# A change to a kernel

A Trainium2 kernel in Tile for eight cores. Each change is traced through the code before it is run; then its result is given, and at the end why.

## The inputs

From the reference program:

~~~python
kernel_name = 'mk_macaron_d1_jaxref_r8_3f96a9'
~~~

The reference program's inputs, by name, type and shape, before any split over the cores:

~~~text
L0_attn_x: bfloat16 [2, 1024, 128]
L0_attn_W_in: bfloat16 [128, 128]
L0_attn_W_k: bfloat16 [256, 128]
L0_attn_W_v: bfloat16 [256, 128]
L0_attn_W_q: bfloat16 [256, 128]
L0_attn_W_beta: bfloat16 [256, 128]
L0_attn_b_beta: bfloat16 [8, 32]
L0_attn_W_out: bfloat16 [128, 256]
L0_ffn_centroids: bfloat16 [64, 128]
L0_ffn_expert_biases: bfloat16 [64]
L0_ffn_Ws_up: bfloat16 [128, 64]
L0_ffn_Ws_down: bfloat16 [64, 128]
L0_ffn_W_up: bfloat16 [64, 128, 64]
L0_ffn_W_down: bfloat16 [64, 64, 128]
~~~

## The kernel

This version passes the check below.

~~~python
from concourse import mybir
import concourse.bass as bass
from concourse.masks import make_identity
F32 = mybir.dt.float32
BF = mybir.dt.bfloat16
AF = mybir.ActivationFunctionType
OP = mybir.AluOpType
AX = mybir.AxisListType
D = 128
E = 64
NP = E // 2
TOK = 256
W = 64
L = 32
C = TOK // L
T = TOK + W
NS = W + L
SEAM = 2.0 ** -7
def input_shard_spec():
    return {}
class Ctx:
    pass
def load_consts(g):
    nc, cp = g.nc, g.cp
    ins = g.ins
    g.identf = cp.tile([128, 128], F32, name="identf")
    make_identity(nc, g.identf[:])
    g.ident = cp.tile([128, 128], BF, name="ident")
    nc.vector.tensor_copy(g.ident[:], g.identf[:])
    g.junk = cp.tile([128, 1], F32, name="junk")
    g.eps = cp.tile([128, 1], F32, name="eps")
    nc.vector.memset(g.eps[:], 1e-5)
    preload(g, AF.Sqrt, g.eps)
def preload(g, func, after):
    g.nc.scalar.activation(g.junk[:1], after[:1, :1], func, scale=0.0)
def load_weights(g):
    nc, cp, ins = g.nc, g.cp, g.ins
    g.wup = cp.tile([128, E, 64], BF, name="wup")
    g.wdn = cp.tile([128, NP, D], BF, name="wdn")
    up = ins["L0_ffn_W_up"][:, :, :].rearrange("e d f -> d e f")
    dn = ins["L0_ffn_W_down"][:, :, :].rearrange("(p a) f d -> (a f) p d", a=2)
    g.cent = cp.tile([64, D], BF, name="cent")
    nc.scalar.dma_start(out=g.cent[:], in_=ins["L0_ffn_centroids"][:, :])
    g.brep = cp.tile([128, E], BF, name="brep")
    nc.scalar.dma_start(out=g.brep[:], in_=ins["L0_ffn_expert_biases"][:].unsqueeze(0).to_broadcast([128, E]))
    g.wsup = cp.tile([128, 128], BF, name="wsup")
    nc.gpsimd.memset(g.wsup[:, 64:], 0.0)
    nc.scalar.dma_start(out=g.wsup[:, :64], in_=ins["L0_ffn_Ws_up"][:, :])
    g.wsdn = cp.tile([128, D], BF, name="wsdn")
    nc.gpsimd.memset(g.wsdn[64:], 0.0)
    nc.scalar.dma_start(out=g.wsdn[:64], in_=ins["L0_ffn_Ws_down"][:, :])
    for eng, w, q in ((nc.sync, 0, 0), (nc.scalar, 0, 1), (nc.sync, 1, 0), (nc.sync, 0, 2), (nc.sync, 1, 1), (nc.sync, 0, 3),
                      (nc.sync, 1, 2), (nc.sync, 1, 3)):
        if w:
            eng.dma_start(out=g.wdn[:, 8 * q:8 * q + 8, :], in_=dn[:, 8 * q:8 * q + 8, :])
        else:
            eng.dma_start(out=g.wup[:, 16 * q:16 * q + 16, :], in_=up[:, 16 * q:16 * q + 16, :])
    g.wnat = {}
    for n, ch in (("W_in", 1), ("W_k", 2), ("W_q", 2), ("W_v", 2), ("W_beta", 2)):
        t = cp.tile([128, ch, D], BF, name="nat_" + n)
        nc.sync.dma_start(out=t[:], in_=ins["L0_attn_" + n][:, :].rearrange("(c p) d -> p c d", p=128))
        g.wnat[n] = t
    g.wonat = cp.tile([128, 256], BF, name="nat_wo")
    nc.sync.dma_start(out=g.wonat[:], in_=ins["L0_attn_W_out"][:, :])
    g.bb = cp.tile([1, 256], BF, name="bb")
    nc.sync.dma_start(out=g.bb[:], in_=ins["L0_attn_b_beta"][:, :].rearrange("h n -> (h n)").unsqueeze(0))
def build_consts(g):
    nc, cp = g.nc, g.cp
    t = cp.tile([128, 32], F32, name="irep0")
    nc.vector.tensor_reduce(t[:], g.identf[:].rearrange("p (u i) -> p i u", u=4), axis=AX.X, op=OP.add)
    g.irep = cp.tile([128, 4, 32], BF, name="irep")
    nc.vector.tensor_copy(g.irep[:], t[:].unsqueeze(1).to_broadcast([128, 4, 32]))
    t2 = cp.tile([128, 4], F32, name="cmask0")
    nc.vector.tensor_reduce(t2[:], g.identf[:].rearrange("p (a c x) -> p c a x", a=4, c=4), axis=AX.XY, op=OP.add)
    g.cmask = cp.tile([128, 4, 32], BF, name="cmask")
    nc.vector.tensor_copy(g.cmask[:], t2[:].unsqueeze(2).to_broadcast([128, 4, 32]))
    g.ksc = cp.tile([128, 1], F32, name="ksc")
    nc.vector.tensor_reduce(g.ksc[:], g.identf[:].rearrange("p (b x) -> p b x", x=8)[:, :, 0:4], axis=AX.XY, op=OP.add,
                            negate=True)
    g.kmask = cp.tile([128, 4, 32], BF, name="kmask")
    nc.vector.tensor_scalar(g.kmask[:], g.cmask[:], g.ksc[:], None, op0=OP.mult)
    g.bones = cp.tile([128, 128], BF, name="bones")
    nc.gpsimd.memset(g.bones[:], 0.0)
    for u in range(4):
        nc.gpsimd.memset(g.bones[32 * u:32 * u + 32, 32 * u:32 * u + 32], 1.0)
    g.bonesf = cp.tile([128, 128], F32, name="bonesf")
    nc.gpsimd.tensor_copy(g.bonesf[:], g.bones[:])
    g.onesf = cp.tile([128, 128], F32, name="onesf")
    nc.gpsimd.memset(g.onesf[:], 1.0)
    g.ones = cp.tile([1, 128], BF, name="ones")
    nc.gpsimd.memset(g.ones[:], 1.0)
    hmt = cp.tile([128, 8], F32, name="hmt")
    nc.gpsimd.memset(hmt[:], 1.0)
    nc.gpsimd.memset(hmt[:, 0:8:4], 0.0)
    g.hm = cp.tile([128, 1], F32, name="hm")
    pv = nc.gpsimd.partition_id()
    nc.gpsimd.tensor_copy(g.hm[:], hmt[:, bass.ds(pv, 1)])
    g.sel = cp.tile([128, E, 64], BF, name="sel")
    for e0 in range(0, E, 16):
        nc.gpsimd.tensor_copy(g.sel[:, e0:e0 + 16], g.ident[:, e0:e0 + 16].unsqueeze(2).to_broadcast([128, 16, 64]))
def alloc_scan(g):
    nc, cp = g.nc, g.cp
    NB, G = T // L, C // 2
    def zeroed(shape, name, eng):
        t = cp.tile(shape, BF, name=name)
        dims = "abcde"[:len(shape) - 1]
        eng.memset(t[:].rearrange("p %s -> p (%s)" % (" ".join(dims), " ".join(dims))).bitcast(F32), 0.0)
        return t
    g.KQ = zeroed([128, L, NB + 1, 2, 8], "KQ", nc.gpsimd)
    g.VT = zeroed([128, L, NB, 2, 8], "VT", nc.gpsimd)
    g.DR = [[zeroed([128, 128], "DR%d_%d" % (q, k), nc.gpsimd) for k in range(3)] for q in range(G)]
    g.DH = [zeroed([128, L + 1, 128], "DH%d" % q, nc.gpsimd) for q in range(G)]
    g.xstart = [cp.tile([128, 128], BF, name="xst%d" % q) for q in range(G)]
    g.xend = [cp.tile([128, 128], BF, name="xen%d" % q) for q in range(G)]
def transpose_weights(g, bank):
    nc, cp = g.nc, g.cp
    g.wT = {}
    for n in ("W_in", "W_k", "W_q", "W_v", "W_beta"):
        src = g.wnat[n]
        ch = src.shape[1]
        t = cp.tile([128, ch * 128], BF, name="T_" + n)
        p = bank(BF)
        for c in range(ch):
            nc.tensor.transpose(p[:, c * 128:c * 128 + 128], src[:, c, :], g.ident[:])
        nc.vector.tensor_copy(t[:], p[:, :ch * 128])
        g.wT[n] = t
    wrep = cp.tile([128, 4, 2, 2, 32], BF, name="wrep")
    for c in range(2):
        nc.gpsimd.tensor_copy(wrep[:, :, c], g.wonat[:].rearrange("p (h u i) -> p u h i", h=2, u=4))
    g.worep = cp.tile([128, 4, D], BF, name="worep")
    for h in range(0, 4, 2):
        p = bank(BF)
        for k in range(2):
            nc.tensor.transpose(p[:, k * 128:k * 128 + 128], wrep[:, h + k].rearrange("p c h i -> p (c h i)"), g.ident[:])
        nc.vector.tensor_copy(g.worep[:, h:h + 2, :].rearrange("p h d -> p (h d)"), p[:, :256])
def layernorm(g, sb, xt, sizes, outs):
    nc = g.nc
    k = len(sizes)
    mv = sb.tile([128, k, 2], F32, name="ln_mv", tag="ln_mv", bufs=1)
    rs = sb.tile([128, k], F32, name="ln_rs", tag="ln_rs", bufs=1)
    nc.vector.memset(mv[:], 1.0)
    for i, n in enumerate(sizes):
        st = sb.tile([128, 6], F32, name="ln_st")
        nc.vector.bn_stats(st[:n], xt[i][:n])
        nc.vector.bn_aggr(mv[:n, i, :], st[:n])
    nc.scalar.activation(rs[:], mv[:, :, 1], AF.Sqrt, bias=g.eps[:])
    preload(g, AF.Silu, rs)
    ri = sb.tile([128, k], F32, name="ln_ri", tag="ln_ri", bufs=1)
    nc.vector.reciprocal(ri[:], rs[:])
    for i, n in enumerate(sizes):
        nc.vector.tensor_scalar(outs[i][:n], xt[i][:n], mv[:n, i, 0:1], ri[:n, i:i + 1], op0=OP.subtract, op1=OP.mult)
def ffn(g, src, dst, sizes, tagp, then=None, mid=None, mid_at=20, w_bufs=3, ph_bufs=2):
    nc, tc = g.nc, g.tc
    offs = [sum(sizes[:i]) for i in range(len(sizes))]
    TT = sum(sizes)
    wide = len(sizes) > 2
    with tc.sbuf_pool(name=tagp + "sb", bufs=1) as sb1, tc.sbuf_pool(name=tagp + "wk", bufs=3) as sb, \
            tc.psum_pool(name=tagp + "py", bufs=1) as py, tc.psum_pool(name=tagp + "pw", bufs=1) as pw:
        def bank(dt=F32):
            return pw.tile([128, 512 if dt == F32 else 1024], dt, name="wb", tag="wb", bufs=w_bufs)
        xnT = sb1.tile([128, TT], BF, name="xnT")
        xnTf = sb1.tile([128, TT], F32, name="xnTf")
        cwT = sb1.tile([128, TT], BF, name="cwT")
        nc.gpsimd.memset(cwT[64:128], 0.0)
        xns = [sb1.tile([128, D], F32, name="xn%d" % i) for i in range(len(sizes))]
        layernorm(g, sb, src, sizes, xns)
        for i, n in enumerate(sizes):
            o = offs[i]
            pt = bank()
            nc.tensor.transpose(pt[:, :n], xns[i][:n], g.identf[:n, :n])
            nc.vector.tensor_copy(xnTf[:, o:o + n], pt[:, :n])
            nc.scalar.copy(xnT[:, o:o + n], pt[:, :n])
        pas = []
        for i, n in enumerate(sizes):
            pa = bank()
            nc.tensor.matmul(pa[:n, :E], lhsT=xnTf[:, offs[i]:offs[i] + n], rhs=g.centT[:], start=True, stop=True)
            pas.append(pa)
        bis, ths = [], []
        for i, n in enumerate(sizes):
            bi = sb.tile([128, E], F32, name="bi")
            nc.vector.tensor_tensor(bi[:n], pas[i][:n, :E], g.brep[:n], op=OP.add)
            th = sb.tile([128, E], F32, name="th")
            nc.scalar.activation(th[:n], pas[i][:n, :E], AF.Tanh, scale=0.5)
            bis.append(bi)
            ths.append(th)
        m8s = [sb.tile([128, 8], F32, name="m8") for _ in sizes]
        for i, n in enumerate(sizes):
            nc.vector.max(m8s[i][:n], bis[i][:n])
        rps = [sb.tile([128, E], F32, name="rp") for _ in sizes]
        for i, n in enumerate(sizes):
            nc.vector.match_replace(out=rps[i][:n], in_to_replace=m8s[i][:n], in_values=bis[i][:n], imm_value=-3.0e38)
        mks = [sb.tile([128, E], F32, name="mk") for _ in sizes]
        for i, n in enumerate(sizes):
            nc.vector.tensor_tensor(mks[i][:n], rps[i][:n], bis[i][:n], op=OP.not_equal)
        w2s = [sb.tile([128, E], F32, name="w2") for _ in sizes]
        s2 = sb.tile([128, len(sizes)], F32, name="s2", bufs=1)
        nc.gpsimd.memset(s2[:], 1.0)
        for i, n in enumerate(sizes):
            nc.vector.scalar_tensor_tensor(w2s[i][:n], ths[i][:n], 1.0, mks[i][:n], op0=OP.add, op1=OP.mult, accum_out=s2[:n, i:i + 1])
        r2 = sb.tile([128, len(sizes)], F32, name="r2", bufs=1)
        nc.vector.tensor_scalar(r2[:], s2[:], 2e-8, None, op0=OP.add)
        nc.vector.reciprocal(r2[:], r2[:])
        for i, n in enumerate(sizes):
            cw = sb.tile([128, E], BF, name="cw")
            nc.vector.tensor_scalar(cw[:n], w2s[i][:n], r2[:n, i:i + 1], None, op0=OP.mult)
            pc = bank(BF)
            nc.tensor.transpose(pc[:64, :n], cw[:n], g.ident[:n, :n])
            nc.vector.tensor_copy(cwT[:64, offs[i]:offs[i] + n], pc[:64, :n])
        if wide:
            yT = py.tile([128, TT], F32, name="yT")
        else:
            ys = [py.tile([128, D], F32, name="y%d" % i) for i in range(len(sizes))]
        def down(w, hw, start, stop):
            if wide:
                nc.tensor.matmul(yT[:], lhsT=w, rhs=hw[:], start=start, stop=stop)
            else:
                for i, n in enumerate(sizes):
                    nc.tensor.matmul(ys[i][:n], lhsT=hw[:, offs[i]:offs[i] + n], rhs=w, start=start, stop=stop)
        with tc.psum_pool(name=tagp + "ph", bufs=ph_bufs) as p1:
            for p in range(-1, NP):
                if mid and p == mid_at:
                    mid(bank)
                ph = p1.tile([128, TT], F32, name="ph", tag="ph")
                up = g.wsup[:] if p < 0 else g.wup[:, 2 * p:2 * p + 2, :].rearrange("d a f -> d (a f)")
                nc.tensor.matmul(ph[:], lhsT=up, rhs=xnT[:], start=True, stop=True)
                h = sb1.tile([128, TT], BF, name="h%d" % p)
                nc.scalar.activation(h[:], ph[:], AF.Silu)
                if p < 0:
                    down(g.wsdn[:], h, True, False)
                    continue
                pcw = bank()[:, :TT]
                nc.tensor.matmul(pcw, lhsT=g.sel[:, 2 * p:2 * p + 2, :].rearrange("k a f -> k (a f)"), rhs=cwT[:],
                                 start=True, stop=True)
                if p % 2:
                    cwb = sb.tile([128, TT], BF, name="cwb")
                    nc.scalar.copy(cwb[:], pcw)
                    pcw = cwb[:]
                hw = sb.tile([128, TT], BF, name="hw")
                nc.vector.tensor_tensor(hw[:], h[:], pcw, op=OP.mult)
                down(g.wdn[:, p, :], hw, False, p == NP - 1)
            if then:
                preload(g, then, h)
        for i, n in enumerate(sizes):
            if wide:
                o = offs[i]
                ysb = sb.tile([128, 128], F32, name="ysb")
                nc.scalar.copy(ysb[:, :n], yT[:, o:o + n])
                y = bank()[:, :D]
                nc.tensor.transpose(y[:n], ysb[:, :n], g.identf[:])
            else:
                y = ys[i]
            nc.vector.scalar_tensor_tensor(dst[i][:n], y[:n], 0.5, src[i][:n], op0=OP.mult, op1=OP.add)
def attention(g, xt, sizes):
    nc, tc = g.nc, g.tc
    offs = [sum(sizes[:i]) for i in range(len(sizes))]
    NB = T // L
    G = C // 2
    with tc.sbuf_pool(name="at", bufs=1) as a1, tc.sbuf_pool(name="atw", bufs=2) as aw:
        KQ, VT, DH, DR = g.KQ, g.VT, g.DH, g.DR
        brep = a1.tile([128, L, NB, 64], BF, name="betarep")
        KN2 = a1.tile([128, NS, 128], BF, name="KN2")
        xnT = a1.tile([128, T], BF, name="axnT")
        xpT = a1.tile([128, 1 + T + L - 1], BF, name="axpT")
        xps = a1.tile([128, L, NB], BF, name="axps")
        nc.gpsimd.memset(xpT[:], 0.0)
        xp = xpT[:, 1:1 + T]
        bd = nc.dram_tensor("beta_d", [4, T, 64], BF)
        with tc.psum_pool(name="ap0", bufs=8) as p0:
            def bank(dt=F32):
                return p0.tile([128, 512 if dt == F32 else 1024], dt, name="bk", tag="bk")
            xns = [aw.tile([128, D], BF, name="axn%d" % i, bufs=1) for i in range(len(sizes))]
            layernorm(g, aw, xt, sizes, xns)
            px = bank()
            for i, n in enumerate(sizes):
                o = offs[i]
                pt = bank(BF)
                nc.tensor.transpose(pt[:, :n], xns[i][:n], g.ident[:n, :n])
                nc.vector.tensor_copy(xnT[:, o:o + n] if i == 0 else xnT[:, W + i - 1:T:2], pt[:, :n])
            nc.tensor.matmul(px[:, :T], lhsT=g.wT["W_in"][:], rhs=xnT[:], start=True, stop=True)
            nc.scalar.activation(xp[:, :W], px[:, :W], AF.Silu, scale=g.hm[:])
            nc.scalar.activation(xp[:, W:], px[:, W:T], AF.Silu)
            nc.vector.tensor_copy(xps[:].rearrange("p s b -> p b s"), xp.rearrange("p (b s) -> p b s", s=L))
            cs = [slice(hh * 128, hh * 128 + 128) for hh in range(2)]
            ss = aw.tile([128, 3, 8], F32, name="ss", bufs=1)
            nc.gpsimd.memset(ss[:], 1.0)
            pk = [bank() for _ in sizes]
            kt = [aw.tile([128, 256], BF, name="kt%d" % i, bufs=1) for i in range(len(sizes))]
            for i, n in enumerate(sizes):
                nc.tensor.matmul(pk[i][:n, :256], lhsT=xp[:, offs[i]:offs[i] + n], rhs=g.wT["W_k"][:], start=True, stop=True)
                sq = aw.tile([128, 256], F32, name="sq", bufs=3)
                nc.scalar.activation(sq[:n], pk[i][:n, :256], AF.Square)
                nc.vector.tensor_reduce(ss[:n, i, :], sq[:n].rearrange("p (h j) -> p h j", h=8), axis=AX.X, op=OP.add)
            xf = xps[:].rearrange("p s b -> p (s b)")
            tbs = []
            for o in range(0, T, 128):
                n = min(128, T - o)
                pb = bank()
                nc.tensor.matmul(pb[:n, :256], lhsT=g.ones[:, :n], rhs=g.bb[:], start=True, stop=False)
                nc.tensor.matmul(pb[:n, :256], lhsT=xf[:, o:o + n], rhs=g.wT["W_beta"][:], start=False, stop=True)
                tb = aw.tile([128, 256], F32, name="tb", bufs=3)
                nc.scalar.activation(tb[:n], pb[:n, :256], AF.Tanh, scale=0.5)
                bt = aw.tile([128, 4, 2, 32], BF, name="bt", bufs=3)
                nc.vector.tensor_scalar(bt[:n].rearrange("p u h i -> p h u i"), tb[:n].rearrange("p (h u i) -> p h u i", h=2, u=4),
                                        0.5, 0.5, op0=OP.mult, op1=OP.add)
                nc.sync.dma_start(out=bd[:, o:o + n, :].rearrange("u t x -> t u x"), in_=bt[:n].rearrange("p u h i -> p u (h i)"))
                bl = brep[:].rearrange("p s b x -> p (s b) x")
                for lo, hi in ((0, 40), (40, 128)) if o == 0 else ((o, o + n),):
                    for u in range(0, 4, 4):
                        src = bd[:, lo:hi, :].rearrange("u t x -> u (t x)").unsqueeze(1).to_broadcast([4, 32, (hi - lo) * 64])
                        nc.sync.dma_start(out=bl[:, lo:hi, :].rearrange("p t x -> p (t x)"), in_=src)
            preload(g, AF.Sqrt, tb)
            rn = aw.tile([128, 3, 8], F32, name="rn", bufs=1)
            nc.scalar.activation(rn[:], ss[:], AF.Sqrt)
            preload(g, AF.Silu, rn[:, 0])
            ra = aw.tile([128, 3, 8], F32, name="ra", bufs=1)
            nc.vector.tensor_scalar(ra[:], rn[:], -1.0, -1e-6, op0=OP.mult, op1=OP.add)
            nc.vector.reciprocal(ra[:], ra[:])
            pkT = [bank(BF) for _ in range(2)]
            for i, n in enumerate(sizes):
                nc.vector.tensor_tensor(kt[i][:n].rearrange("p (h j) -> p h j", h=8), pk[i][:n, :256].rearrange("p (h j) -> p h j", h=8),
                                        ra[:n, i, :].unsqueeze(2).to_broadcast([n, 8, 32]), op=OP.mult)
                for hh in range(2):
                    nc.tensor.transpose(pkT[hh][:, offs[i]:offs[i] + n], kt[i][:n, cs[hh]], g.ident[:n, :n])
            def blocks(dst, src, nb, act):
                for u in range(4):
                    r = slice(32 * u, 32 * u + 32)
                    (nc.scalar.copy if act else nc.vector.tensor_copy)(
                        dst(u)[r].rearrange("p s b -> p b s"), src[r, :nb * L].rearrange("p (b s) -> p b s", s=L))
            for hh in range(2):
                pv = bank()
                nc.tensor.matmul(pv[:, :T], lhsT=g.wT["W_v"][:, cs[hh]], rhs=xp, start=True, stop=True)
                blocks(lambda u: VT[:, :, :, hh, u], pv, NB, hh)
            for hh in range(2):
                pq = bank()
                nc.tensor.matmul(pq[:, :T + L], lhsT=g.wT["W_q"][:, cs[hh]], rhs=xpT[:], start=True, stop=True)
                blocks(lambda u: KQ[:, :, :, hh, 4 + u], pq, NB + 1, True)
            for hh in range(2):
                blocks(lambda u: KQ[:, :, 0:NB, hh, u], pkT[hh], NB, False)
        cell = a1.tile([128, 2, 4, C, L], BF, name="cell")
        xstart, xend = g.xstart, g.xend
        with tc.psum_pool(name="pu", bufs=1) as pu, tc.psum_pool(name="pr", bufs=3) as pr, \
                tc.psum_pool(name="pm", bufs=1) as pm, tc.sbuf_pool(name="xs", bufs=2) as xs:
            def window(t, s):
                b, r = divmod(s, L)
                return t[:, r, b:b + C, :, :].rearrange("p c h x -> p (c h x)")
            def kn_transpose(s0, n):
                pk = pm.tile([128, n, 128], BF, name="pkn", tag="pm")
                for s in range(s0, s0 + n):
                    nc.tensor.transpose(pk[:, s - s0, :], window(KQ, s), g.ident[:])
                return s0, n, pk
            def kn_evacuate(s0, n, pk):
                if s0 < W:
                    nc.scalar.copy(KN2[:, s0:s0 + n, :], pk[:])
                else:
                    nc.scalar.activation(KN2[:, s0:s0 + n, :], pk[:], AF.Copy, scale=g.ksc[:])
            def cell_tile():
                return pm.tile([128, 8, C, 2, 4], F32, name="pto", tag="pm")
            def cell_mm(pt, s0, lo, hi):
                for s in range(s0 + lo, s0 + hi):
                    for q in range(G):
                        idq = g.ident[:, 32 * q:32 * q + 32].rearrange("p (a x) -> p a x", x=8)[:, :, 4:8]
                        nc.tensor.matmul(pt[:, s - s0, 2 * q:2 * q + 2].rearrange("p c h u -> p (c h u)"),
                                         lhsT=DH[q][:, s + 1, :], rhs=idq, start=True, stop=True)
            def cell_act(s0, n, pt):
                sil = aw.tile([128, n, C, 2, 4], BF, name="sil")
                nc.scalar.activation(sil[:].rearrange("p s c h u -> p (s c h u)"), pt[:].rearrange("p s c h u -> p (s c h u)"), AF.Silu)
                for hh in range(2):
                    nc.vector.tensor_tensor(cell[:, hh, :, :, s0:s0 + n].rearrange("p u c s -> p s c u"),
                                            pt[:, :, :, hh, :], sil[:, :, :, hh, :], op=OP.mult)
            X = []
            for q in range(G):
                x0 = xs.tile([128, 128], BF, name="X%d" % q)
                nc.vector.memset(x0[:], 0.0)
                X.append(x0)
            AHEAD, cells, done = 8, {}, (0, 0)
            for s0 in range(0, AHEAD, 4):
                kn_evacuate(*kn_transpose(s0, 4))
            Rt, bst, dlt = {}, {}, {}
            def v_mm(s, q):
                R = pr.tile([128, 128], F32, name="R", tag="R")
                Rt[s, q] = R
                if s < NS:
                    nc.tensor.matmul(R[:], lhsT=window(VT, s), rhs=g.irep[:].rearrange("p c i -> p (c i)"),
                                     start=True, stop=False)
            def front(s, q):
                rows = slice(32 * q, 32 * q + 32)
                R = Rt.pop((s, q))
                nc.tensor.matmul(R[:], lhsT=window(KQ, s), rhs=X[q][:], start=s == NS, stop=True)
                if s < NS:
                    bs = xs.tile([128, 2, 64], BF, name="bs%d" % q)
                    b, r = divmod(s, L)
                    (nc.gpsimd if q % 2 == 0 else nc.vector).tensor_tensor(
                        bs[:], X[q][:].rearrange("p (c x) -> p c x", c=2), brep[:, r, b + 2 * q:b + 2 * q + 2, :], op=OP.mult)
                    bst[s, q] = bs
                dl = DH[q][:, s - W, :] if s >= W else DR[q][s % 3][:]
                nc.vector.tensor_tensor(dl[rows], R[rows, :], (g.cmask if s >= W else g.kmask)[rows].rearrange("p c i -> p (c i)"), op=OP.mult)
                dlt[s, q] = dl
            Ut = {}
            def back_b(s, q):
                if s == NS:
                    return
                bs = bst.pop((s, q))
                U = pu.tile([128, 128], F32, name="U%d" % q)
                nc.tensor.matmul(U[:], lhsT=g.ident[:], rhs=bs[:].rearrange("p c x -> p (c x)"), start=True, stop=False)
                Ut[s, q] = U
            def back(s, q):
                dl = dlt.pop((s, q))
                if s == NS:
                    return
                U = Ut.pop((s, q))
                nc.tensor.matmul(U[:], lhsT=KN2[:, s, :], rhs=dl, start=False, stop=True)
                xn = xstart[q] if s == W - 1 else xend[q] if s == NS - 1 else xs.tile([128, 128], BF, name="X%d" % q)
                nc.scalar.activation(xn[:], U[:], AF.Tanh)
                X[q] = xn
            ticks = [(s, q) for s in range(NS + 1) for q in range(G)]
            with tc.manual_schedule(engines={mybir.EngineType.PE, mybir.EngineType.DVE, mybir.EngineType.Activation,
                                             mybir.EngineType.Pool}):
                v_mm(*ticks[0])
                for n in range(len(ticks) + 2):
                    q = n % G
                    prev = ticks[n - 2] if n >= 2 else None
                    if q == 0 and n < len(ticks):
                        front(*ticks[n])
                    if prev:
                        back_b(*prev)
                    kn = q == 3 and n // G + AHEAD < NS
                    if kn:
                        kn = kn_transpose(n // G + AHEAD, 1)
                    if prev and q >= 2:
                        back(*prev)
                    if kn:
                        kn_evacuate(*kn)
                    if q > 0 and n < len(ticks):
                        front(*ticks[n])
                    if prev and q < 2:
                        back(*prev)
                    if n + 1 < len(ticks):
                        v_mm(*ticks[n + 1])
                    m = n - G * (NS - AHEAD + 1)
                    if m >= 0 and m % 2 == 0:
                        blk, part = divmod(m // 2, 8)
                        if 8 * blk + part + W < n // G - 1:
                            if part == 0:
                                cells[blk] = cell_tile()
                            cell_mm(cells[blk], 8 * blk, part, part + 1)
                            done = blk, part + 1
                            if part == 7:
                                cell_act(8 * blk, 8, cells[blk])
            blk, part = done
            while blk < L // 8:
                if part == 0:
                    cells[blk] = cell_tile()
                if part < 8:
                    cell_mm(cells[blk], 8 * blk, part, 8)
                    cell_act(8 * blk, 8, cells[blk])
                blk, part = blk + 1, 0
        with tc.psum_pool(name="pyo", bufs=1) as pyo:
            for tt in range(2):
                yo = pyo.tile([128, D], F32, name="yo%d" % tt)
                for h in range(8):
                    hh, u = divmod(h, 4)
                    nc.tensor.matmul(yo[:], lhsT=cell[:, hh, u].rearrange("p c s -> p (c s)")[:, tt:TOK:2],
                                     rhs=g.worep[:, u, :], start=h == 0, stop=h == 7)
                nc.vector.tensor_tensor(xt[1 + tt][:], xt[1 + tt][:], yo[:], op=OP.add)
def seam_errors(g, ends):
    nc, sb = g.nc, g.cp
    gp = nc.gpsimd
    end = sb.tile([128, 8, 64], F32, name="end")
    dif = sb.tile([128, 8, 64], F32, name="dif")
    pp = gp.partition_id()
    for q in range(4):
        n = 2 if q < 3 else 1
        gp.tensor_copy(end[:, 2 * q + 1:2 * q + 1 + n, :].rearrange("p a f -> p (a f)"), g.xend[q][:, :64 * n])
    gp.tensor_scalar(end[:, 0], ends[:, bass.ds((pp + 7) % 8, 1), :].rearrange("p a f -> p (a f)"), g.hm[:], None, op0=OP.mult)
    for q in range(4):
        gp.tensor_tensor(dif[:, 2 * q:2 * q + 2].rearrange("p a f -> p (a f)"), g.xstart[q][:],
                         end[:, 2 * q:2 * q + 2].rearrange("p a f -> p (a f)"), op=OP.subtract)
    gp.tensor_tensor(dif[:], dif[:], dif[:], op=OP.mult)
    gp.tensor_scalar(end[:], end[:], SEAM, None, op0=OP.mult)
    gp.tensor_tensor(end[:], end[:], end[:], op=OP.mult)
    gp.tensor_tensor(dif[:], dif[:], end[:], op=OP.subtract)
    v = dif[:].rearrange("p c (h i) -> p (c h) i", h=2)
    k = 16
    while k:
        gp.tensor_tensor(v[:, :, 0:k], v[:, :, 0:k], v[:, :, k:2 * k], op=OP.add)
        k //= 2
    return v[:, :, 0]
def seam_flag(g, bank, dsum, flag):
    nc, sb = g.nc, g.cp
    pe = bank()
    nc.tensor.matmul(pe[:, :16], lhsT=g.bonesf[:], rhs=dsum, start=True, stop=True)
    worst = sb.tile([128, 1], F32, name="worst")
    nc.vector.tensor_reduce(worst[:], pe[:, :16], axis=AX.X, op=OP.max)
    over = sb.tile([128, 1], F32, name="over")
    nc.vector.tensor_scalar(over[:], worst[:], 0.0, None, op0=OP.is_gt)
    pe = bank()
    nc.tensor.matmul(pe[:, :1], lhsT=g.onesf[:], rhs=over[:], start=True, stop=True)
    nc.vector.tensor_scalar(flag, pe[:, :1], 0.5, None, op0=OP.is_gt)
def sequential(g, of):
    nc, tc, ins = g.nc, g.tc, g.ins
    NT, H = 2048, 256
    xf = ins["L0_attn_x"][:, :, :].rearrange("b t d -> (b t) d")
    x1d = nc.dram_tensor("x1_d", [NT, D], F32)
    kqd = nc.dram_tensor("kq_d", [NT, 2, H], F32)
    with tc.sbuf_pool(name="sqs", bufs=1) as sp:
        vb = sp.tile([128, 2, 2, NT], F32, name="vb")
        sqT = sp.tile([128, 2, NT], F32, name="sqT")
        S = sp.tile([128, 4, 32], F32, name="S")
        woT = sp.tile([128, 2, D], F32, name="woT")
        bbc = sp.tile([128, 2], F32, name="bbc")
        wof = sp.tile([128, 256], F32, name="wof")
        nc.vector.tensor_copy(wof[:], g.wonat[:])
        with tc.psum_pool(name="sq0", bufs=2) as ps:
            for hh in range(2):
                p = ps.tile([128, 128], F32, name="pwo")
                nc.tensor.transpose(p[:], wof[:, hh * 128:hh * 128 + 128], g.identf[:])
                nc.vector.tensor_copy(woT[:, hh, :], p[:])
                pb = ps.tile([128, 1], F32, name="pbb")
                nc.tensor.matmul(pb[:], lhsT=g.bb[:, hh * 128:hh * 128 + 128], rhs=g.ones[:, :1], start=True, stop=True)
                nc.vector.tensor_scalar(bbc[:, hh:hh + 1], pb[:], 0.5, None, op0=OP.mult)
        def load(sb, src, r, dt):
            ts = []
            for i in range(2):
                t = sb.tile([128, D], F32, name="lx%d" % i)
                if dt == F32:
                    nc.sync.dma_start(out=t[:], in_=src[bass.ds(r * 256 + 128 * i, 128), :])
                else:
                    b = sb.tile([128, D], dt, name="lb%d" % i)
                    nc.sync.dma_start(out=b[:], in_=src[bass.ds(r * 256 + 128 * i, 128), :])
                    nc.vector.tensor_copy(t[:], b[:])
                ts.append(t)
            return ts
        with tc.For_i(0, 8, 1) as r, tc.sbuf_pool(name="sq1", bufs=1) as sb:
            xt = load(sb, xf, r, BF)
            ffn(g, xt, xt, [128, 128], "s1")
            for i in range(2):
                nc.sync.dma_start(out=x1d[bass.ds(r * 256 + 128 * i, 128), :], in_=xt[i][:])
            xns = [sb.tile([128, D], BF, name="sxn%d" % i) for i in range(2)]
            layernorm(g, sb, xt, [128, 128], xns)
            xnT = sb.tile([128, 256], BF, name="sxnT")
            xpT = sb.tile([128, 256], BF, name="sxpT")
            with tc.psum_pool(name="sq1p", bufs=1) as ps:
                for i in range(2):
                    pt = ps.tile([128, 128], BF, name="spt")
                    nc.tensor.transpose(pt[:], xns[i][:], g.ident[:])
                    nc.vector.tensor_copy(xnT[:, 128 * i:128 * i + 128], pt[:])
                px = ps.tile([128, 256], F32, name="spx")
                nc.tensor.matmul(px[:], lhsT=g.wT["W_in"][:], rhs=xnT[:], start=True, stop=True)
                nc.scalar.activation(xpT[:], px[:], AF.Silu)
                for hh in range(2):
                    cs = slice(hh * 128, hh * 128 + 128)
                    pv = ps.tile([128, 256], F32, name="spv")
                    nc.tensor.matmul(pv[:], lhsT=g.wT["W_v"][:, cs], rhs=xpT[:], start=True, stop=True)
                    nc.vector.tensor_copy(vb[:, 0, hh, bass.ds(r * 256, 256)], pv[:])
                    pb = ps.tile([128, 256], F32, name="spb")
                    nc.tensor.matmul(pb[:], lhsT=g.wT["W_beta"][:, cs], rhs=xpT[:], start=True, stop=True)
                    th = sb.tile([128, 256], F32, name="sth%d" % hh)
                    nc.scalar.activation(th[:], pb[:], AF.Tanh, scale=0.5, bias=bbc[:, hh:hh + 1])
                    nc.vector.tensor_scalar(vb[:, 1, hh, bass.ds(r * 256, 256)], th[:], 0.5, 0.5, op0=OP.mult, op1=OP.add)
                for i in range(2):
                    kq = sb.tile([128, 2, H], F32, name="skq%d" % i)
                    pk = ps.tile([128, 256], F32, name="spk")
                    nc.tensor.matmul(pk[:], lhsT=xpT[:, 128 * i:128 * i + 128], rhs=g.wT["W_k"][:], start=True, stop=True)
                    ksq = sb.tile([128, 256], F32, name="sksq%d" % i)
                    nc.scalar.activation(ksq[:], pk[:], AF.Square)
                    nr = sb.tile([128, 8], F32, name="snr%d" % i)
                    nc.vector.tensor_reduce(nr[:], ksq[:].rearrange("p (h j) -> p h j", h=8), axis=AX.X, op=OP.add)
                    nc.scalar.activation(nr[:], nr[:], AF.Sqrt)
                    nc.vector.tensor_scalar(nr[:], nr[:], 1e-6, None, op0=OP.add)
                    nc.vector.reciprocal(nr[:], nr[:])
                    nc.vector.tensor_tensor(kq[:, 0, :].rearrange("p (u h j) -> p h u j", u=4, h=2),
                                            pk[:].rearrange("p (h u j) -> p h u j", u=4, h=2),
                                            nr[:].rearrange("p (h u) -> p h u", h=2).unsqueeze(3).to_broadcast([128, 2, 4, 32]), op=OP.mult)
                    pq = ps.tile([128, 256], F32, name="spq")
                    nc.tensor.matmul(pq[:], lhsT=xpT[:, 128 * i:128 * i + 128], rhs=g.wT["W_q"][:], start=True, stop=True)
                    nc.vector.tensor_copy(kq[:, 1, :].rearrange("p (u h j) -> p h u j", u=4, h=2),
                                          pq[:].rearrange("p (h u j) -> p h u j", u=4, h=2))
                    nc.sync.dma_start(out=kqd[bass.ds(r * 256 + 128 * i, 128), :, :], in_=kq[:])
        nc.vector.memset(S[:], 0.0)
        TB = 16
        with tc.For_i(0, 1024, TB) as t0, tc.sbuf_pool(name="sq2", bufs=1) as sb, tc.sbuf_pool(name="sq3", bufs=2) as wk:
            KQ = sb.tile([128, 2, TB, 2, 2, 32], F32, name="sKQ")
            for u in range(4):
                for b in range(2):
                    for w in range(2):
                        src = kqd[bass.ds(t0 + b * 1024, TB), w, :].rearrange("t (u x) -> t u x", u=4)[:, u, :]
                        nc.sync.dma_start(out=KQ[32 * u:32 * u + 32, b, :, w].rearrange("p t h j -> p t (h j)"),
                                          in_=src.unsqueeze(0).to_broadcast([32, TB, 64]))
            vbl = sb.tile([128, 2, TB, 2, 2], F32, name="vbl")
            for w in range(2):
                for b in range(2):
                    for hh in range(2):
                        nc.vector.tensor_copy(vbl[:, w, :, b, hh], vb[:, w, hh, bass.ds(t0 + b * 1024, TB)])
            sq = sb.tile([128, TB, 4], F32, name="ssq")
            for t in range(TB):
                kn, q = (KQ[:, :, t, w, :, :] for w in range(2))
                v, be = (vbl[:, w, t, :, :].rearrange("p b h -> p (b h)") for w in range(2))
                m = wk.tile([128, 4, 32], F32, name="sm")
                m4 = m[:].rearrange("p (b h) j -> p b h j", b=2)
                S4 = S[:].rearrange("p (b h) j -> p b h j", b=2)
                nc.vector.tensor_tensor(m4, S4, kn, op=OP.mult)
                dl = wk.tile([128, 4], F32, name="sdl")
                nc.vector.tensor_reduce(dl[:], m[:], axis=AX.X, op=OP.add)
                nc.vector.tensor_tensor(dl[:], v, dl[:], op=OP.subtract)
                nc.vector.tensor_tensor(m4, kn, dl[:].rearrange("p (b h) -> p b h", b=2).unsqueeze(3).to_broadcast([128, 2, 2, 32]), op=OP.mult)
                nc.vector.tensor_tensor(S[:], S[:], be.unsqueeze(2).to_broadcast([128, 4, 32]), op=OP.mult)
                nc.vector.tensor_tensor(S[:], S[:], m[:], op=OP.add)
                nc.scalar.activation(S[:], S[:], AF.Tanh)
                m2 = wk.tile([128, 4, 32], F32, name="sm2")
                nc.vector.tensor_tensor(m2[:].rearrange("p (b h) j -> p b h j", b=2), S4, q, op=OP.mult)
                nc.vector.tensor_reduce(sq[:, t, :], m2[:], axis=AX.X, op=OP.add)
            for b in range(2):
                for hh in range(2):
                    nc.vector.tensor_copy(sqT[:, hh, bass.ds(t0 + b * 1024, TB)], sq[:, :, 2 * b + hh])
        with tc.For_i(0, 8, 1) as r, tc.sbuf_pool(name="sq4", bufs=1) as sb:
            xt = load(sb, x1d, r, F32)
            ce = sb.tile([128, 2, 256], F32, name="sce")
            for hh in range(2):
                nc.scalar.activation(ce[:, hh, :], sqT[:, hh, bass.ds(r * 256, 256)], AF.Silu)
                nc.vector.tensor_tensor(ce[:, hh, :], ce[:, hh, :], sqT[:, hh, bass.ds(r * 256, 256)], op=OP.mult)
            with tc.psum_pool(name="sq4p", bufs=1) as ps:
                for i in range(2):
                    yo = ps.tile([128, D], F32, name="syo%d" % i)
                    for hh in range(2):
                        nc.tensor.matmul(yo[:], lhsT=ce[:, hh, 128 * i:128 * i + 128], rhs=woT[:, hh, :], start=hh == 0, stop=hh == 1)
                    nc.vector.tensor_tensor(xt[i][:], xt[i][:], yo[:], op=OP.add)
            ffn(g, xt, xt, [128, 128], "s2")
            for i in range(2):
                o = sb.tile([128, D], BF, name="so%d" % i)
                nc.vector.tensor_copy(o[:], xt[i][:])
                nc.sync.dma_start(out=of[bass.ds(r * 256 + 128 * i, 128), :], in_=o[:])
def kernel(tc, ins, outs):
    nc = tc.nc
    g = Ctx()
    g.nc, g.tc, g.ins = nc, tc, ins
    out = outs[0]
    with tc.sbuf_pool(name="const", bufs=1) as cp:
        g.cp = cp
        pid = nc.sync.partition_id()
        xf = ins["L0_attn_x"][:, :, :].rearrange("b t d -> (b t) d")
        xb0 = cp.tile([128, D], BF, name="xb0")
        xb1 = cp.tile([128, 2, D], BF, name="xb1")
        xb = [xb0[:], xb1[:, 0, :], xb1[:, 1, :]]
        hoff = ((pid + 7) % 8) * 256 + 192
        nc.sync.dma_start(out=xb1[:], in_=xf[bass.ds(pid * 256, 256), :].rearrange("(p t) d -> p t d", t=2))
        nc.sync.dma_start(out=xb0[:64], in_=xf[bass.ds(hoff, 64), :])
        load_consts(g)
        load_weights(g)
        build_consts(g)
        sizes = [64, 128, 128]
        xt = [cp.tile([128, D], F32, name="xt%d" % i) for i in range(3)]
        g.centT = cp.tile([128, E], F32, name="centT")
        with tc.psum_pool(name="pw", bufs=1) as ps:
            pcn = ps.tile([128, 64], BF, name="pcn", tag="tr")
            nc.tensor.transpose(pcn[:], g.cent[:], g.ident[:64, :64])
            nc.vector.tensor_copy(g.centT[:], pcn[:])
        ffn(g, xb, xt, sizes, "f1", AF.Sqrt, lambda bank: transpose_weights(g, bank), w_bufs=4, ph_bufs=3)
        alloc_scan(g)
        attention(g, xt, sizes)
        every = cp.tile([128, 8, 2 * D + 8], BF, name="every")
        ends = cp.tile([128, 8, 64], BF, name="ends")
        with tc.collective(replica_groups=[list(range(8))], shared_outs=[every[:], ends[:]], sems=2) as cc:
            recv, recv2 = cc.sems
            cc.remote_dma_broadcast_einops(ends[:], g.xend[3][:, 64:], remote_sem=recv2, repeat="R p f -> S p R f")
            mine = cp.tile([128, 2 * D + 8], BF, name="mine")
            nc.gpsimd.memset(mine[:, 2 * D:], 0.0)
            cc.wait_inc(recv2, 16, acquire=[ends[:]])
            dsum = seam_errors(g, ends)
            ffn(g, xt[1:], [mine[:, i * D:(i + 1) * D] for i in range(2)], sizes[1:], "f2",
                mid=lambda bank: seam_flag(g, bank, dsum, mine[:, 2 * D:2 * D + 1]), mid_at=8)
            cc.remote_dma_broadcast_einops(every[:], mine[:], remote_sem=recv, repeat="R p f -> S p R f")
            cc.wait_inc(recv, 16, acquire=[every[:]])
        of = out[:, :, :].rearrange("b t d -> (b t) d")
        nc.sync.dma_start(out=of.rearrange("(r p t) d -> p r (t d)", r=8, t=2), in_=every[:, :, :2 * D])
        redo = cp.tile([1, 1], mybir.dt.int32, name="redo")
        nc.vector.tensor_reduce(redo[:], every[:1, :, 2 * D:2 * D + 1], axis=AX.XY, op=OP.max)
        with tc.If(nc.values_load(redo[:], min_val=0, max_val=1) > 0):
            sequential(g, of)
~~~

## The check

Each version is built for the chip and then run in the instruction-level simulator with its race detector on. The run must end, and the outputs must be finite and agree with the reference within bounds. A version can fail by a data race, a semaphore race, a deadlock, NaN or inf, wrong values, a read of memory that it has not written, or a refusal by the build. The simulator fills memory that was never written with NaN and refuses most reads of bytes that still belong to an earlier tile. Tile gives a tile its slot at its first write; tiles of one tag take their slots in the order in which the code first writes them, while other ready work may be reordered; a deadlock over slots is found when the kernel is built. The race detector takes semaphore waits and drains, with what follows from them, as order. Queue order serves between TensorE's matmuls and transposes, except in the row-tile case below; on another engine it does not order a compute instruction's write after an earlier compute instruction's read, whatever the distance. It also counts as data races, when nothing orders them, two engines on one PSUM bank and 32-partition quadrant, reads included; two matmuls from different row tiles of one tiling mode into one bank and quadrant; and two Pool instructions in which different Q7 cores both read or both write the same 16 partitions, the cores being counted from each operand's start partition. A wait on an engine's compute instruction covers its earlier compute instructions. Most reads of SBUF or PSUM bytes last written under another tensor's name are refused, padding included.

## Change 1, to the kernel above

~~~diff
--- before.py
+++ after.py
@@ -10,10 +10,13 @@
 E = 64
 NP = E // 2
 TOK = 256
-W = 64
+HALO = 64
+GS = 16
+W = HALO - GS
+DECAY = 0.85
 L = 32
 C = TOK // L
-T = TOK + W
+T = TOK + HALO
 NS = W + L
 SEAM = 2.0 ** -7
 def input_shard_spec():
@@ -95,6 +98,12 @@
     g.hm = cp.tile([128, 1], F32, name="hm")
     pv = nc.gpsimd.partition_id()
     nc.gpsimd.tensor_copy(g.hm[:], hmt[:, bass.ds(pv, 1)])
+    rk = cp.tile([128, 32], F32, name="rk")
+    for i in range(32):
+        nc.gpsimd.memset(rk[:, i:i + 1], -DECAY ** (GS - 1 - i) if i < GS else 0.0)
+    nc.gpsimd.tensor_tensor(rk[:], rk[:], t[:], op=OP.mult)
+    g.gw = cp.tile([128, 1], F32, name="gw")
+    nc.vector.tensor_reduce(g.gw[:], rk[:], axis=AX.X, op=OP.add)
     g.sel = cp.tile([128, E, 64], BF, name="sel")
     for e0 in range(0, E, 16):
         nc.gpsimd.tensor_copy(g.sel[:, e0:e0 + 16], g.ident[:, e0:e0 + 16].unsqueeze(2).to_broadcast([128, 16, 64]))
@@ -106,7 +115,7 @@
         dims = "abcde"[:len(shape) - 1]
         eng.memset(t[:].rearrange("p %s -> p (%s)" % (" ".join(dims), " ".join(dims))).bitcast(F32), 0.0)
         return t
-    g.KQ = zeroed([128, L, NB + 1, 2, 8], "KQ", nc.gpsimd)
+    g.KQ = zeroed([128, L, NB, 2, 8], "KQ", nc.gpsimd)
     g.VT = zeroed([128, L, NB, 2, 8], "VT", nc.gpsimd)
     g.DR = [[zeroed([128, 128], "DR%d_%d" % (q, k), nc.gpsimd) for k in range(3)] for q in range(G)]
     g.DH = [zeroed([128, L + 1, 128], "DH%d" % q, nc.gpsimd) for q in range(G)]
@@ -275,11 +284,11 @@
                 o = offs[i]
                 pt = bank(BF)
                 nc.tensor.transpose(pt[:, :n], xns[i][:n], g.ident[:n, :n])
-                nc.vector.tensor_copy(xnT[:, o:o + n] if i == 0 else xnT[:, W + i - 1:T:2], pt[:, :n])
+                nc.vector.tensor_copy(xnT[:, o:o + n] if i == 0 else xnT[:, HALO + i - 1:T:2], pt[:, :n])
             nc.tensor.matmul(px[:, :T], lhsT=g.wT["W_in"][:], rhs=xnT[:], start=True, stop=True)
-            nc.scalar.activation(xp[:, :W], px[:, :W], AF.Silu, scale=g.hm[:])
-            nc.scalar.activation(xp[:, W:], px[:, W:T], AF.Silu)
-            nc.vector.tensor_copy(xps[:].rearrange("p s b -> p b s"), xp.rearrange("p (b s) -> p b s", s=L))
+            nc.scalar.activation(xp[:, :HALO], px[:, :HALO], AF.Silu, scale=g.hm[:])
+            nc.scalar.activation(xp[:, HALO:], px[:, HALO:T], AF.Silu)
+            nc.vector.tensor_copy(xps[:].rearrange("p s b -> p b s"), xpT[:, 1 + GS:1 + GS + T].rearrange("p (b s) -> p b s", s=L))
             cs = [slice(hh * 128, hh * 128 + 128) for hh in range(2)]
             ss = aw.tile([128, 3, 8], F32, name="ss", bufs=1)
             nc.gpsimd.memset(ss[:], 1.0)
@@ -315,27 +324,52 @@
             ra = aw.tile([128, 3, 8], F32, name="ra", bufs=1)
             nc.vector.tensor_scalar(ra[:], rn[:], -1.0, -1e-6, op0=OP.mult, op1=OP.add)
             nc.vector.reciprocal(ra[:], ra[:])
+            gv = []
+            for i, n in enumerate(sizes):
+                pv = bank()
+                nc.tensor.matmul(pv[:n, :256], lhsT=xp[:, offs[i]:offs[i] + n], rhs=g.wT["W_v"][:], start=True, stop=True)
+                t = aw.tile([128, 256], BF, name="gv%d" % i, bufs=1)
+                nc.scalar.activation(t[:n], pv[:n, :256], AF.Copy, scale=g.gw[:n])
+                gv.append(t)
             pkT = [bank(BF) for _ in range(2)]
+            for hh in range(2):
+                nc.vector.memset(pkT[hh][:, T:T + GS].bitcast(F32), 0.0)
             for i, n in enumerate(sizes):
                 nc.vector.tensor_tensor(kt[i][:n].rearrange("p (h j) -> p h j", h=8), pk[i][:n, :256].rearrange("p (h j) -> p h j", h=8),
                                         ra[:n, i, :].unsqueeze(2).to_broadcast([n, 8, 32]), op=OP.mult)
                 for hh in range(2):
                     nc.tensor.transpose(pkT[hh][:, offs[i]:offs[i] + n], kt[i][:n, cs[hh]], g.ident[:n, :n])
-            def blocks(dst, src, nb, act):
+            def blocks(dst, src, act):
                 for u in range(4):
                     r = slice(32 * u, 32 * u + 32)
                     (nc.scalar.copy if act else nc.vector.tensor_copy)(
-                        dst(u)[r].rearrange("p s b -> p b s"), src[r, :nb * L].rearrange("p (b s) -> p b s", s=L))
+                        dst(u)[r].rearrange("p s b -> p b s"), src[r].rearrange("p (b s) -> p b s", s=L))
             for hh in range(2):
                 pv = bank()
-                nc.tensor.matmul(pv[:, :T], lhsT=g.wT["W_v"][:, cs[hh]], rhs=xp, start=True, stop=True)
-                blocks(lambda u: VT[:, :, :, hh, u], pv, NB, hh)
+                nc.tensor.matmul(pv[:, :T], lhsT=g.wT["W_v"][:, cs[hh]], rhs=xpT[:, 1 + GS:1 + GS + T], start=True, stop=True)
+                blocks(lambda u: VT[:, :, :, hh, u], pv[:, :T], hh)
             for hh in range(2):
                 pq = bank()
-                nc.tensor.matmul(pq[:, :T + L], lhsT=g.wT["W_q"][:, cs[hh]], rhs=xpT[:], start=True, stop=True)
-                blocks(lambda u: KQ[:, :, :, hh, 4 + u], pq, NB + 1, True)
+                nc.tensor.matmul(pq[:, :T], lhsT=g.wT["W_q"][:, cs[hh]], rhs=xpT[:, GS:GS + T], start=True, stop=True)
+                blocks(lambda u: KQ[:, :, :, hh, 4 + u], pq[:, :T], True)
+            X = []
+            for q in range(G):
+                pg = bank()
+                x0 = a1.tile([128, 2, 2, 32], BF, name="X0_%d" % q)
+                for cl in range(2):
+                    tok = L * (2 * q + cl)
+                    i = 0 if tok < HALO else 1 + (tok - HALO) // 128
+                    r = slice(tok - offs[i], tok - offs[i] + 32)
+                    for hh in range(2):
+                        nc.tensor.matmul(pg[:, (2 * cl + hh) * 128:(2 * cl + hh) * 128 + 128], lhsT=kt[i][r, cs[hh]],
+                                         rhs=gv[i][r, cs[hh]], start=True, stop=True)
+                for u in range(4):
+                    r = slice(32 * u, 32 * u + 32)
+                    nc.scalar.copy(x0[r].rearrange("p c h i -> p (c h) i"),
+                                   pg[r].rearrange("p (m u i) -> p m u i", m=4, u=4)[:, :, u, :])
+                X.append(x0[:].rearrange("p c h i -> p (c h i)"))
             for hh in range(2):
-                blocks(lambda u: KQ[:, :, 0:NB, hh, u], pkT[hh], NB, False)
+                blocks(lambda u: KQ[:, :, :, hh, u], pkT[hh][:, GS:GS + T], False)
         cell = a1.tile([128, 2, 4, C, L], BF, name="cell")
         xstart, xend = g.xstart, g.xend
         with tc.psum_pool(name="pu", bufs=1) as pu, tc.psum_pool(name="pr", bufs=3) as pr, \
@@ -367,11 +401,6 @@
                 for hh in range(2):
                     nc.vector.tensor_tensor(cell[:, hh, :, :, s0:s0 + n].rearrange("p u c s -> p s c u"),
                                             pt[:, :, :, hh, :], sil[:, :, :, hh, :], op=OP.mult)
-            X = []
-            for q in range(G):
-                x0 = xs.tile([128, 128], BF, name="X%d" % q)
-                nc.vector.memset(x0[:], 0.0)
-                X.append(x0)
             AHEAD, cells, done = 8, {}, (0, 0)
             for s0 in range(0, AHEAD, 4):
                 kn_evacuate(*kn_transpose(s0, 4))
@@ -385,12 +414,12 @@
             def front(s, q):
                 rows = slice(32 * q, 32 * q + 32)
                 R = Rt.pop((s, q))
-                nc.tensor.matmul(R[:], lhsT=window(KQ, s), rhs=X[q][:], start=s == NS, stop=True)
+                nc.tensor.matmul(R[:], lhsT=window(KQ, s), rhs=X[q], start=s == NS, stop=True)
                 if s < NS:
                     bs = xs.tile([128, 2, 64], BF, name="bs%d" % q)
                     b, r = divmod(s, L)
                     (nc.gpsimd if q % 2 == 0 else nc.vector).tensor_tensor(
-                        bs[:], X[q][:].rearrange("p (c x) -> p c x", c=2), brep[:, r, b + 2 * q:b + 2 * q + 2, :], op=OP.mult)
+                        bs[:], X[q].rearrange("p (c x) -> p c x", c=2), brep[:, r, b + 2 * q:b + 2 * q + 2, :], op=OP.mult)
                     bst[s, q] = bs
                 dl = DH[q][:, s - W, :] if s >= W else DR[q][s % 3][:]
                 nc.vector.tensor_tensor(dl[rows], R[rows, :], (g.cmask if s >= W else g.kmask)[rows].rearrange("p c i -> p (c i)"), op=OP.mult)
@@ -411,7 +440,7 @@
                 nc.tensor.matmul(U[:], lhsT=KN2[:, s, :], rhs=dl, start=False, stop=True)
                 xn = xstart[q] if s == W - 1 else xend[q] if s == NS - 1 else xs.tile([128, 128], BF, name="X%d" % q)
                 nc.scalar.activation(xn[:], U[:], AF.Tanh)
-                X[q] = xn
+                X[q] = xn[:]
             ticks = [(s, q) for s in range(NS + 1) for q in range(G)]
             with tc.manual_schedule(engines={mybir.EngineType.PE, mybir.EngineType.DVE, mybir.EngineType.Activation,
                                              mybir.EngineType.Pool}):
@@ -641,13 +670,13 @@
         xb0 = cp.tile([128, D], BF, name="xb0")
         xb1 = cp.tile([128, 2, D], BF, name="xb1")
         xb = [xb0[:], xb1[:, 0, :], xb1[:, 1, :]]
-        hoff = ((pid + 7) % 8) * 256 + 192
+        hoff = ((pid + 7) % 8) * TOK + TOK - HALO
         nc.sync.dma_start(out=xb1[:], in_=xf[bass.ds(pid * 256, 256), :].rearrange("(p t) d -> p t d", t=2))
-        nc.sync.dma_start(out=xb0[:64], in_=xf[bass.ds(hoff, 64), :])
+        nc.sync.dma_start(out=xb0[:HALO], in_=xf[bass.ds(hoff, HALO), :])
         load_consts(g)
         load_weights(g)
         build_consts(g)
-        sizes = [64, 128, 128]
+        sizes = [HALO, 128, 128]
         xt = [cp.tile([128, D], F32, name="xt%d" % i) for i in range(3)]
         g.centT = cp.tile([128, E], F32, name="centT")
         with tc.psum_pool(name="pw", bufs=1) as ps:
~~~

### Trace

1. The diff, in order.
 - Constants: `HALO = 64`, `GS = 16`, `W = 48`, `T = TOK + HALO = 320`, so `NS = 80`.
 - `build_consts`: new `rk` [128,32] and `g.gw` [128,1], on Pool and DVE.
 - `alloc_scan`: `KQ` loses one block (NB = 10).
 - `attention` head: `HALO` replaces `W` in slices of `xnT` and `xp`; `xps` reads `xpT[:, 17:337]`.
 - New `gv` loop: three `bank()` tiles of tag `bk`, three SBUF tiles.
 - `pkT` gets a memset of columns 320..335.
 - `blocks` loses `nb`; the V and Q matmuls take shifted slices.
 - New `pg`/`X0_q` loop: one bank per q, eight-column-group products, ACT copies. The old zero `X` loop goes, and `X[q]` holds an AP.
 - `kernel`: `hoff`, `xb0` and `sizes` spelled with `HALO`, same numbers.

2. `rk` and `gw`. Is the `t` in `nc.gpsimd.tensor_tensor(rk[:], rk[:], t[:], op=OP.mult)` the right tile? `t` is `irep0` [128,32]; later names there are `t2` and `hmt`, so it still holds p mod 32 one-hot rows. All 32 columns of `rk` are memset: i=0 gives -0.85^15, i=15 gives -1, i=16..31 give 0. The reduce leaves one weight per partition in `g.gw`, fp32. Every Pool operand starts at partition 0, so each core stays on its own lanes. Closed.

3. Shapes under `W = 48`. Does any window run off `KQ` with NB = 10? At s = 0, b=0, r=0, blocks 0..7. At s = 47, b=1, r=15, blocks 1..8. At s = NS = 80, b=2, r=16, blocks 2..9, inside 10. `brep` at s=79, q=3 takes blocks 8..9. `DH[q][:, s - W, :]` ends at 80-48 = 32, inside L+1 = 33. `KN2` has 80 entries; the last single transpose is at n//4 = 71, while cell work starts at n = 4·73 = 292, so tag `pm` does not interleave the two. All close by count.

4. Unwritten bytes. `xpT` is 352 wide and memset to 0 before use. `xpT[:, 17:337]` and `xpT[:, 16:336]` lie inside it. `pkT[hh][:, 16:336]` reads 320..335, which no transpose writes: `nc.vector.memset(pkT[hh][:, T:T + GS].bitcast(F32), 0.0)` writes exactly 16 bf16 as 8 fp32 words. The DVE write into PSUM is 4-byte, as the PSUM page of the Trainium skill requires. A later transpose into that bank clears flag bits, not data, so the zeros stay. Closed.

5. `gv`. ACT reads `pv[:n, :256]` with `scale=g.gw[:n]`, an fp32 [n,1] operand, and writes rows :n of `gv%d`. For i=0, n=64, the rows used later are 0..63; for i=1 and 2, all 128. The lines `kt[i][r, cs[hh]]` and `gv[i][r, cs[hh]]` therefore read written rows.

6. Slots of tag `bk`, 8 of them. Live at the third `gv` bank: three `pk`, perhaps three `pb`, three `pv`. The `pb` tiles end at the `tb` activations, which come earlier and do not depend on `gv`. The allocator draws from a free pool. After that: two `pkT`, two `pv`, two `pq`, four `pg`; each `pv`, `pq` and `pg` ends at its own copies, and the `pkT` tiles end at the final `blocks`. Each wait is on an earlier reader, so no cycle is seen.

7. The `pg` matmuls by hand. Each contracts over `r`, 32 partitions.
 - q=0: cl=0, tok=0, i=0, r=0:32; cl=1, tok=32, r=32:64.
 - q=1: tok=64 and 96, i=1, r=0:32 and 32:64.
 - q=2: tok=128 and 160, i=1, r=64:96 and 96:128.
 - q=3: tok=192 and 224, i=2, r=0:32 and 32:64.

 Start partitions 0/32/64/96 are legal tile rows. `lhsT` has 128 columns, so the output covers all 128 partitions, four quadrants. Columns are `(2 * cl + hh) * 128`: 0, 128, 256, 384, all in the one 2 KiB bank of `pg`.

8. Does anything order cl=0 against cl=1? For q=0 the sequence is two matmuls with row tile 0, then two with row tile 32, same tiling mode (32 rows, 128 columns), same bank, same quadrants. The columns are disjoint, but the PSUM page of the Trainium skill states that different row tiles may not access one bank at the same time and that software must synchronise them; it reports that two such writes raise the collision error. Queue order between TensorE instructions, which serves elsewhere, does not serve across row tiles of one tiling mode that write one bank and quadrant. Is there a semaphore between them by accident? Operands `kt[0]` and `gv[0]` are ready before the first of the four, and the next reader of `pg` is the ACT copy after all four. No other engine's result stands between the second and third matmul. Tile adds no wait between two TensorE writes of one tensor, only queue order. The pair stays unordered. The same holds for q=1, 2 and 3.

9. Do accumulate flags add a fault? Every one has `start=True, stop=True` on distinct columns; clearing the bits leaves data, so no partial sum is lost. Values would be right if the order held.

10. The remaining places. `X0_%d` lives in pool `a1`, and is fully written: u = 0..3 copies 32-partition groups, [32, 4, 32] on both sides. `X[q]` as an AP agrees with `X[q] = xn[:]` and with both uses in `front`. Token alignment: scan step s of chunk c is token 32c+16+s, the initial state sums the 16 tokens before it, and at s = 47 the token is 32c+63, the same seam as before. The accuracy of that linear start depends on the decay fit, and cannot be settled from the lines; the seam flag can still send the run to `sequential`.

11. Weighing. Operand shapes and partition starts are legal, so the build is likely to finish. The row-tile pair in `pg` is met on every schedule, before the scan begins, and disjoint columns do not excuse it. Wrong values from the approximate start are only possible and come later. The forecast is a data race in the `pg` bank between the matmuls of cl=0 and cl=1.

Verdict before the run: it fails with a data race (chance of passing: 6 in 100).

### Result

The version failed with a data race.

~~~text
concourse.bass_interp.WorkerRaceCondition: Worker process crashed during simulation: 1 (exit code 1), 2 (exit code 1), 3 (exit code 1), 4 (exit code 1), 5 (exit code 1), 6 (exit code 1), 7 (exit code 1), 8 (exit code 1)
Worker 1 raised bass_rust.PsumBankConflict: PSUM bank conflict (core 0): PE WRITE(bk_928) and the earlier PE WRITE(bk_928) both use PSUM bank 5, partitions 0-31, and nothing orders them: the earlier instruction is PE instruction #295 and engine PE is only synchronized with PE instructions through #269. PSUM collision: two Tensor Engine matmuls from different row tiles (stationary operands at SBUF partitions 0 and 32, tiling mode 32x128) write the same PSUM bank quadrant (partitions 0-127 and 0-127) without ordering. The PE array runs different row tiles of one tiling mode concurrently; on trn2 [cut]
Prior Instruction I-931 :  PE Matmult out=[dt.float32@bk_928_set+128:[[512, 128], [1, 128]]] in=[dt.bfloat16@gv0_881_set+128:[[256, 32], [1, 128]], dt.bfloat16@kt0_829_set+128:[[256, 32], [1, 128]]] start_tensor_calc=True stop_tensor_calc=True tile_size=(32, 128) tile_position=(0, 0) ldweights=False  layer=timed_kernel
Current Instruction I-932 :  PE Matmult out=[dt.float32@bk_928_set+256:[[512, 128], [1, 128]]] in=[dt.bfloat16@gv0_881_set+8192:[[256, 32], [1, 128]], dt.bfloat16@kt0_829_set+8192:[[256, 32], [1, 128]]] start_tensor_calc=True stop_tensor_calc=True tile_size=(32, 128) tile_position=(32, 0) ldweights=False  layer=timed_kernel
Prior Instruction Traceback:
File "kernel.py", line 688, in kernel
attention(g, xt, sizes)
File "kernel.py", line 364, in attention
nc.tensor.matmul(pg[:, (2 * cl + hh) * 128:(2 * cl + hh) * 128 + 128], lhsT=kt[i][r, cs[hh]],
~~~

## Trying a fix

Step 8 found this fault. I-931 and I-932 (`bk_928`, column offsets 128 and 256, bank 5) are q=0's last product of cl=0 and first of cl=1, row tiles 0 and 32 in mode 32x128. A repair must separate the two row tiles of all four q.

~~~diff
--- before.py
+++ after.py
@@ -355,17 +355,16 @@
             X = []
             for q in range(G):
-                pg = bank()
                 x0 = a1.tile([128, 2, 2, 32], BF, name="X0_%d" % q)
                 for cl in range(2):
+                    pg = bank()
                     tok = L * (2 * q + cl)
                     i = 0 if tok < HALO else 1 + (tok - HALO) // 128
                     r = slice(tok - offs[i], tok - offs[i] + 32)
                     for hh in range(2):
-                        nc.tensor.matmul(pg[:, (2 * cl + hh) * 128:(2 * cl + hh) * 128 + 128], lhsT=kt[i][r, cs[hh]],
+                        nc.tensor.matmul(pg[:, hh * 128:hh * 128 + 128], lhsT=kt[i][r, cs[hh]],
                                          rhs=gv[i][r, cs[hh]], start=True, stop=True)
-                for u in range(4):
-                    r = slice(32 * u, 32 * u + 32)
-                    nc.scalar.copy(x0[r].rearrange("p c h i -> p (c h) i"),
-                                   pg[r].rearrange("p (m u i) -> p m u i", m=4, u=4)[:, :, u, :])
+                    for u in range(4):
+                        ru = slice(32 * u, 32 * u + 32)
+                        nc.scalar.copy(x0[ru, cl], pg[ru, :256].rearrange("p (m u i) -> p m u i", m=2, u=4)[:, :, u, :])
                 X.append(x0[:].rearrange("p c h i -> p (c h i)"))
             for hh in range(2):
~~~

Each `pg` now has one row tile, and live tiles never share a bank. A reused bank waits for the readers of its previous tile, which follow that tile's matmuls. Eight `pg` tiles replace four beside the two held `pkT`; their readers free them without a cycle. Both sides of the copies are [32, 2, 32]. Accuracy of the shortened scan behind the linear start remains the main risk, though the seam flag guards it. Chance of passing: 77 in 100.

The patched version passed the check.

The passing run confirms that one `pg` per `cl` removes the race, that the eight `pg` tiles bring no slot deadlock, and that the values stay within bounds; whether `sequential` ran is not shown. The patched version was not run on a chip. The patch cures the fault: each bank holds one row tile while in use, and the matmuls of `cl` = 0 and 1 stay free to overlap. It gives up no part of the change and costs one more `pg` tile and four more ACT copies per `q`. The same loop covers all four `q`, and no other place to mend shows.

## Why change 1 failed

The deciding rule stands in the message and on the PSUM page of the Trainium skill: TensorE writes from different row tiles of one tiling mode into one bank and quadrant need explicit synchronisation, disjoint columns notwithstanding. Before the change the scan began from zeroed `X` tiles, so no matmul there contracted over a 32-row slice. A chip would be harmed: the page reports error 1004 for such writes at four or more fp32 columns, and these write 128.

The trace in hindsight. Step 8 decided it, with the right tiles, bank and missing order; step 7 supplied the row starts. Two counts are false. Step 1 calls the loop "eight-column-group products", while each q has two `cl` times two `hh`, four products of 128 columns. Step 5 counts all 128 rows of `gv2` as used later, while q=3 reads only rows 0..63 of it, as step 7 lists; all 128 are written, so its conclusion stands. The failed run itself bears out step 6, which saw no cycle: a deadlock over slots is found when the kernel is built, and this version reached the simulator. The pass of the patched version, which keeps the memset, settles in the simulator the zero columns of `pkT` in step 4. The accuracy doubt in step 10 stays open: `DECAY` and `GS` are unchanged and the outputs pass, but whether that pass went through `sequential` is not shown.

To carry over. When a change slices matmul operands by partition for a contraction over part of the 128 rows, compute each start partition. Check that matmuls of one tiling mode that share a PSUM bank and quadrant have the same row tile, or are ordered by a wait or an explicit drain; disjoint columns do not help.
